# A change to a kernel

A Trainium2 kernel in Tile. Each change is traced through the code before it is run; then its result is given, and at the end why.

## The inputs

From the reference program:

~~~python
kernel_name = 'mk_macaron_d1_jaxref_r4_edfe48'
_drawn_inputs = setup_inputs
def setup_inputs(seed: int=0):
    np.random.seed(seed)
    _w = jnp.asarray
    def _L0_attn_setup():
        import jax, jax.numpy as jnp
        import numpy as np
        B, T, D = (2, 512, 256)
        H = 16
        HD = D // H
        WINDOW = 128
        N_GLOBAL = 1
        SCALE = 1.0 / np.sqrt(HD)
        def _attend_mask(T):
            idx = jnp.arange(T)
            dist = jnp.abs(idx[:, None] - idx[None, :])
            attend = dist <= WINDOW
            glb = idx < N_GLOBAL
            attend = attend | glb[:, None] | glb[None, :]
            return attend
        key = jax.random.key(seed)
        ks = jax.random.split(key, 5)
        scale_w = 1.0 / np.sqrt(D)
        return {'x': jax.random.normal(ks[0], (B, T, D), dtype=jnp.float32), 'Wq': jax.random.normal(ks[1], (D, D), dtype=jnp.float32) * scale_w, 'Wk': jax.random.normal(ks[2], (D, D), dtype=jnp.float32) * scale_w, 'Wv': jax.random.normal(ks[3], (D, D), dtype=jnp.float32) * scale_w, 'Wo': jax.random.normal(ks[4], (D, D), dtype=jnp.float32) * scale_w}
    _L0_attn_in = _L0_attn_setup()
    def _L0_ffn_setup():
        import jax, jax.numpy as jnp
        import numpy as np
        CAPACITY_FACTOR = 1.25
        key = jax.random.key(seed)
        ks = jax.random.split(key, 6)
        B, S, H, E = (4, 1024, 256, 8)
        scale = 1.0 / np.sqrt(H)
        return {'tokens': jax.random.normal(ks[0], (B, S, H), dtype=jnp.float32), 'gate_w': jax.random.normal(ks[1], (E, H), dtype=jnp.float32) * scale, 'w1': jax.random.normal(ks[2], (E, H, H), dtype=jnp.float32) * scale, 'b1': jax.random.normal(ks[3], (E, H), dtype=jnp.float32) * 0.01, 'w2': jax.random.normal(ks[4], (E, H, H), dtype=jnp.float32) * scale, 'b2': jax.random.normal(ks[5], (E, H), dtype=jnp.float32) * 0.01}
    _L0_ffn_in = _L0_ffn_setup()
    _d = {'L0_attn_x': _L0_attn_in['x'], 'L0_attn_Wq': _L0_attn_in['Wq'], 'L0_attn_Wk': _L0_attn_in['Wk'], 'L0_attn_Wv': _L0_attn_in['Wv'], 'L0_attn_Wo': _L0_attn_in['Wo'], 'L0_ffn_gate_w': _L0_ffn_in['gate_w'], 'L0_ffn_w1': _L0_ffn_in['w1'], 'L0_ffn_b1': _L0_ffn_in['b1'], 'L0_ffn_w2': _L0_ffn_in['w2'], 'L0_ffn_b2': _L0_ffn_in['b2']}
    _x0 = _d['L0_attn_x']
    _d['L0_attn_x'] = jax.random.normal(jax.random.fold_in(jax.random.key(seed), 1), (4, 2048, 256), dtype=_x0.dtype)
    del _x0
    return _d
def setup_inputs(seed=0):
    import zlib
    import numpy as np
    out = dict(_drawn_inputs(seed))
    spreads = {}
    factors = {}
    for name, (base, spread) in spreads.items():
        noise = np.random.default_rng([zlib.crc32(name.encode()), seed]).standard_normal(out[name].shape)
        drawn = base * np.exp(spread * noise) if base else spread * noise
        out[name] = jnp.asarray(drawn.astype(out[name].dtype))
    for name, factor in factors.items():
        out[name] = (out[name] * factor).astype(out[name].dtype)
    return out
~~~

## The kernel

This version passes the check below. Parts that the changes do not touch are left out, as marked.

~~~python
from contextlib import ExitStack
import numpy as np
import concourse.bass as bass
import concourse.tile as tile
from concourse import mybir
from concourse.bass import ds
from concourse._compat import with_exitstack
F32 = mybir.dt.float32
F32R = mybir.dt.float32r
I32 = mybir.dt.int32
AF = mybir.ActivationFunctionType
ALU = mybir.AluOpType
AX = mybir.AxisListType
ET = mybir.EngineType
PSUM = bass.MemoryType.PSUM
P = 128
D = 256
H = 16
HD = 16
E = 8
WIN = 128
EPS = 1e-5
SCALE = 0.25
NEG = -1.0e30
ALL = (ET.PE, ET.DVE, ET.Activation, ET.Pool, ET.SP)
C_ID = 0
# ... lines 27 to 32 left out
def constants():
# ... lines 34 to 37 left out
    for h in range(2):
        for j in range(H):
            c[:, C_BD + h * H + j] = (j == 8 * h + p // HD)
    c[:, C_REV:C_REV + E] = E - np.arange(E)
    c[:, C_HM:C_HM + H] = (p[:, None] % H == np.arange(H)[None])
# ... lines 43 to 48 left out
def macaron(ctx: ExitStack, tc: tile.TileContext, x, wq, wk, wqT, wkT, wvT, woT,
            gT, w1T, b1, w2T, b2, cst, out):
    nc = tc.nc
    N = x.shape[0]
    T = 2048
    B = N // T
    NT = N // P
    NCH = N // 512
    CAP = int(1.25 * N / E)
    qD = tc.dram_tile([B * 2 * D, T], F32, name="qD")
    kD = tc.dram_tile([B * 2 * D, T], F32, name="kD")
    qp = tc.dram_tile([B * D, T], F32, name="qp")
# ... lines 61 to 67 stand in the diff
    cs = keep.tile([P, C_N], F32, name="cs")
    nc.sync.dma_start(cs, cst)
    ident = cs[:, C_ID:C_ID + P]
    ones = cs[:, C_ONE:C_ONE + P]
    bdm = cs[:, C_BD:C_BD + 32].rearrange("p (h j) -> p h j", h=2)
# ... lines 73 to 84 stand in the diff
        nc.vector.tensor_tensor(out=l_, in0=src, in1=h_, op=ALU.subtract)
    def kview(w):
        return w.rearrange("(k p) n -> p k n", p=P)
    def layernorm(pool, xt, nt, parts=P, tag=""):
        st = pool.tile([parts, nt, 6], F32, name="st" + tag)
        mv = pool.tile([parts, nt, 2], F32, name="mv" + tag)
        for t in range(nt):
            nc.vector.bn_stats(out=st[:, t, :], in_=xt[:, t, :])
        for t in range(nt):
            nc.vector.bn_aggr(out=mv[:, t, :], in_=st[:, t, :])
        ve = pool.tile([parts, nt], F32, name="ve" + tag)
        r = pool.tile([parts, nt], F32, name="r" + tag)
        tm = pool.tile([parts, nt], F32, name="tm" + tag)
        nc.vector.tensor_scalar(out=ve, in0=mv[:, :, 1], scalar1=EPS, scalar2=None, op0=ALU.add)
        nc.scalar.activation(tm, ve, AF.Ln)
        nc.scalar.activation(r, tm, AF.Exp, scale=-0.5)
        nc.vector.tensor_tensor(out=tm, in0=r, in1=r, op=ALU.mult)
# ... lines 102 to 108 stand in the diff
        return xh
    def mm3(out_, lh, ll, rh, rl, start, stop):
        nc.tensor.matmul(out_, lh, rh, start=start, stop=False)
        nc.tensor.matmul(out_, lh, rl, start=False, stop=False)
        nc.tensor.matmul(out_, ll, rh, start=False, stop=stop)
    class Proj:
        def __init__(self, stack, redo):
            self.redo = redo
            sfx = "r" if redo else ""
            self.w = w = stack.enter_context(tc.tile_pool(name="pw" + sfx, bufs=1))
            self.s = stack.enter_context(tc.tile_pool(name="ps" + sfx, bufs=2))
            self.pp = stack.enter_context(tc.tile_pool(name="pp" + sfx, bufs=1, space=PSUM))
            self.pv = stack.enter_context(tc.tile_pool(name="pv" + sfx, bufs=2, space=PSUM))
            self.pq = stack.enter_context(tc.tile_pool(name="pq" + sfx, bufs=3 if redo else 4, space=PSUM))
            nb = 1 if redo else B
# ... lines 124 to 127 left out
            self.wf = wf = w.tile([P, 2, 776], F32, name="wf")
            wn = w.tile([P, 2, 512], F32, name="wn")
            x0 = w.tile([B, 1, D], F32, name="x0")
            src = x1 if redo else x
            nc.sync.dma_start(x0[:, 0, :], src.rearrange("(b t) d -> b t d", b=B)[:, 0, :])
# ... lines 133 to 142 left out
            pt = self.pq.tile([P, 512], F32, name="qk")
# ... lines 144 to 147 left out
            pr = self.pq.tile([P, 512], F32, name="qk")
# ... lines 149 to 159 left out
            ah = w.tile([P, B, 2, 32], F32R, name="ah")
            al = w.tile([P, B, 2, 32], F32R, name="al")
# ... lines 162 to 175 left out
            else:
                for b in range(B):
                    nc.sync.dma_start(aD[b * P:(b + 1) * P, 0:64], f32(ah[:, b]).rearrange("p k n -> p (k n)"))
                    nc.sync.dma_start(aD[b * P:(b + 1) * P, 64:128], f32(al[:, b]).rearrange("p k n -> p (k n)"))
# ... lines 180 to 183 left out
        def chunk(self, b, cc):
            redo = self.redo
            s = self.s
            tok = ds(b * T + cc * 512, 512)
            crow = ds(b * (4 * P) + cc * P, P)
            cols = ds(cc * 512, 512)
            vb = 0 if redo else b
            xt = s.tile([P, 4, D], F32, name="xt")
            src = x1 if redo else x
            nc.sync.dma_start(xt, src[tok, :].rearrange("(t p) d -> p t d", p=P))
            if not redo:
                nc.gpsimd.dma_start(x1[tok, :].rearrange("(t p) d -> p t d", p=P), xt)
            xh = layernorm(s, xt, 4)
            px = self.pp.tile([P, 2, 512], F32, name="px")
            for t in range(4):
                for k in range(2):
                    nc.tensor.transpose(px[:, k, t * P:(t + 1) * P], xh[:, t, k * P:(k + 1) * P], ident)
            xT_h = s.tile([P, 2, 512], F32R, name="xT_h")
            xT_l = s.tile([P, 2, 512], F32R, name="xT_l")
# ... lines 203 to 211 stand in the diff
                    tk = slice(t * P, (t + 1) * P)
# ... lines 213 to 219 stand in the diff
            for m in range(4):
                pq = self.pq.tile([P, 512], F32, name="qk")
                for k in range(2):
                    mk = slice(m * P, (m + 1) * P)
                    mm3(pq, self.qk_h[:, k, mk], self.qk_l[:, k, mk], xT_h[:, k, :], xT_l[:, k, :],
                        k == 0, k == 1)
                th = s.tile([P, 512], F32R, name="th", bufs=3)
                tl = s.tile([P, 512], F32R, name="tl", bufs=3)
                split(th, tl, pq)
                dst = (qD if m < 2 else kD).rearrange("(b h l d) t -> b l h d t", h=H, l=2, d=HD)
                hs = slice(8 * (m % 2), 8 * (m % 2) + 8)
                for l, tt in enumerate((th, tl)):
                    nc.sync.dma_start(dst[ds(b, 1), l, hs, :, cols], f32(tt))
                if m < 2:
                    tp = s.tile([P, 16, 32], F32, name="tp")
                    nc.gpsimd.tensor_copy(tp, f32(th).rearrange("p (g i) -> p i g", i=16))
                    nc.sync.dma_start(qp[ds(b * D + m * P, P), cols], tp.rearrange("p i g -> p (i g)"))
    def route(pool, psum, lg, name):
        bc = lambda a: a.unsqueeze(2).to_broadcast([P, NT, E])
        bce = lambda a: a.unsqueeze(1).to_broadcast([P, NT, E])
        red = pool.tile([P, NT], F32, name="red")
        pr = pool.tile([P, NT, E], F32, name="pr")
        wt = pool.tile([P, NT, E], F32, name="wt")
        t0 = pool.tile([P, NT, E], F32, name="t0")
        o1 = pool.tile([P, NT, E], F32, name="o1")
        TT = nc.vector.tensor_tensor
        TR = nc.vector.tensor_reduce
        TR(out=red, in_=lg, op=ALU.max, axis=AX.X)
        TT(out=pr, in0=lg, in1=bc(red), op=ALU.subtract)
        nc.scalar.activation(pr, pr, AF.Exp)
        TR(out=red, in_=pr, op=ALU.add, axis=AX.X)
        nc.vector.reciprocal(red, red)
        TT(out=pr, in0=pr, in1=bc(red), op=ALU.mult)
        for k in range(2):
            src = pr if k == 0 else wt
            TR(out=red, in_=src, op=ALU.max, axis=AX.X)
            TT(out=t0, in0=src, in1=bc(red), op=ALU.is_ge)
            TT(out=t0, in0=t0, in1=bce(rev), op=ALU.mult)
            TR(out=red, in_=t0, op=ALU.max, axis=AX.X)
            TT(out=t0 if k else o1, in0=t0, in1=bc(red), op=ALU.is_equal)
            if k == 0:
                nc.vector.scalar_tensor_tensor(out=wt, in0=o1, scalar=-4.0, in1=pr, op0=ALU.mult, op1=ALU.add)
        TT(out=o1, in0=o1, in1=t0, op=ALU.add)
        TT(out=wt, in0=pr, in1=o1, op=ALU.mult)
        cnt = pool.tile([P, E], F32, name="cnt")
        TR(out=cnt, in_=o1.rearrange("p t e -> p e t"), op=ALU.add, axis=AX.X)
        pc = psum.tile([P, E], F32, name="pc")
        nc.tensor.matmul(pc, ones, cnt, start=True, stop=True)
        kp = pool.tile([P, E], F32, name="kp")
        nc.vector.tensor_scalar(out=kp, in0=pc, scalar1=float(CAP), scalar2=None, op0=ALU.is_le)
        fl = pool.tile([1, 1], I32, name="fl")
        TR(out=fl, in_=kp[0:1, :], op=ALU.max, axis=AX.X)
        v = nc.values_load(fl[0:1, 0:1], engines=ALL, min_val=0, max_val=1,
                           skip_runtime_bounds_check_because="a comparison's result, 0 or 1")
        return v, wt, kp
    def ffn(wt, kp, src, dst):
        with ExitStack() as st:
            w = st.enter_context(tc.tile_pool(name="fw", bufs=1))
            s = st.enter_context(tc.tile_pool(name="fs", bufs=1))
            ps = st.enter_context(tc.tile_pool(name="fp", bufs=2, space=PSUM))
# ... lines 280 to 292 left out
            with tc.For_i(0, NT, 1) as i:
# ... lines 294 to 297 left out
                xh = layernorm(s, acc, 1, tag="f")
                px = ps.tile([P, 2, P], F32, name="fx")
                for k in range(2):
                    nc.tensor.transpose(px[:, k, :], xh[:, 0, k * P:(k + 1) * P], ident)
                xT = s.tile([P, 2, P], F32, name="fxT")
                nc.vector.tensor_copy(xT, px)
                for e in range(E):
# ... lines 305 to 310 left out
                                             start=(k == 0), stop=(k == 1))
                        nc.scalar.activation(z[:, f, :], ph[:, f, :], AF.Identity, bias=b1s[:, e, f:f + 1])
                    nc.scalar.activation(ez, z, AF.Exp, scale=-1.0)
                    nc.vector.tensor_scalar(out=ez, in0=ez, scalar1=1.0, scalar2=None, op0=ALU.add)
                    nc.vector.reciprocal(ez, ez)
                    nc.vector.tensor_tensor(out=z, in0=z, in1=ez, op=ALU.mult)
                    py = ps.tile([P, D], F32, name="fy")
                    for k in range(2):
                        nc.tensor.matmul(py, z[:, k, :], w2s[:, e, k, :], start=(k == 0), stop=False)
                    nc.tensor.matmul(py, ones[0:1, :], b2s[:, e, :], start=False, stop=True)
# ... lines 321 to 326 stand in the diff
            pj.chunk(c // 4, c % 4)
# ... lines 328 to 338 stand in the diff
                pj = Proj(st2, True)
                with tc.For_i(0, B, 1) as ib:
                    pj.batch(ib)
                    with tc.For_i(0, 4, 1) as ic:
# ... lines 343 to 369 stand in the diff
        mx_tiles = {}
        ef = {}
        def load_khm(hh, qc):
            b, hf = divmod(hh, 2)
            lo, hi = max(0, 512 * qc - P), min(T, 512 * qc + 640)
            t_ = b2_.tile([P, 768], F32R, name="khm")
            src = kD.rearrange("(b h l d) t -> b l h d t", h=H, l=2, d=HD)[b, 0, 8 * hf:8 * hf + 8, :, lo:hi]
            nc.sync.dma_start(f32(t_[:, lo - (512 * qc - P):hi - (512 * qc - P)]), src)
            kh_tiles[hh, qc] = t_
        def load_bd(hh, sc):
            b, hf = divmod(hh, 2)
            t_ = bd_t[sc % 3]
            src = qp[b * D + hf * P:b * D + (hf + 1) * P, :].rearrange("r (c i g) -> r c i g", c=4, g=32)
            g0 = 16 * (sc % 2)
            for j in range(8):
                r = slice(j * HD, (j + 1) * HD)
                nc.sync.dma_start(f32(t_[r, r, :]), src[r, sc // 2, :, g0:g0 + 16])
        def max_group(hh, g):
            if g == 0:
                load_khm(hh, 0)
                load_bd(hh, 0)
                load_bd(hh, 1)
            if g % 16 == 0 and g // 16 + 2 < 8:
                load_bd(hh, g // 16 + 2)
            if g % 32 == 8 and g < 96:
# ... lines 395 to 440 stand in the diff
            vb = b2_.tile([P, D], F32, name="v0b")
            nc.gpsimd.dma_start(vb, vD[b * 4 * P:b * 4 * P + 1, 0:D].to_broadcast([P, D]))
            v0[b] = vb
            TR = nc.vector.tensor_reduce
            TT = nc.vector.tensor_tensor
            m1 = b2_.tile([P, H], F32, name="m1")
            TR(out=m1, in_=sq[:, b].rearrange("p t h -> p h t"), op=ALU.max, axis=AX.X)
            px = p_x.tile([P, 512], F32, name="px")
            nc.tensor.transpose(px[0:H, 0:P], m1, ident)
            m2 = b2_.tile([H, 1], F32, name="m2")
            TR(out=m2, in_=px[0:H, 0:P], op=ALU.max, axis=AX.X)
            dg = b2_.tile([H, H], F32, name="dg")
            nc.vector.tensor_scalar(out=dg, in0=ident[0:H, 0:H], scalar1=m2, scalar2=None, op0=ALU.mult)
            px = p_x.tile([P, 512], F32, name="px")
            nc.tensor.matmul(px[:, 0:H], ones[0:H, :], dg, start=True, stop=True)
            p0 = b2_.tile([P, 16, H], F32, name="p0", bufs=1)
            TT(out=p0, in0=sq[:, b], in1=px[:, 0:H].unsqueeze(1).to_broadcast([P, 16, H]), op=ALU.subtract)
            nc.scalar.activation(p0, p0, AF.Exp, scale=SCALE)
            TR(out=m1, in_=p0.rearrange("p t h -> p h t"), op=ALU.add, axis=AX.X)
            px = p_x.tile([P, 512], F32, name="px")
# ... lines 461 to 483 stand in the diff
            b, u = divmod(U, 4)
            kt = kp_t[sq_]
            cols = slice(1024 * sq_, 1024 * sq_ + 1024)
            for pr in range(2):
                for s in range(2):
                    r = (b * H + 4 * u + 2 * pr + s) * 32
                    q = 64 * s
                    nc.sync.dma_start(f32(kt[q:q + 32, pr, :]), kD[r:r + 32, cols])
                    nc.sync.dma_start(f32(kt[q + 32:q + 48, pr, :]), kD[r:r + 16, cols])
# ... lines 493 to 499 stand in the diff
                    q = 64 * s
                    nc.sync.dma_start(f32(qt[q:q + 16, pr, :]), qD[r:r + 16, :])
                    nc.sync.dma_start(f32(qt[q + 16:q + 48, pr, :]), qD[r:r + 32, :])
            units[U] = qt
        def load_v(b, c):
            nc.gpsimd.dma_start(vt_t[c][:, :, 0:HD, :].rearrange("p t d h -> p t (d h)"),
                                vD[(4 * b + c) * P:(4 * b + c + 1) * P, :].rearrange("p (t n) -> p t n", t=4))
        def load_m(U):
            b, u = divmod(U, 4)
            qt = f32(units[U])
            for pr in range(2):
                r = b * H + 4 * u + 2 * pr
                nc.sync.dma_start(bass.AP(qt.tensor, qt.offset + 48 * 2 * T + pr * T, [[64 * 2 * T, 2], [1, T]]),
                                  mD[r:r + 2, :])
        pt_tiles = {}
        pv_tiles = {}
        aq = {}
        def scores(U, kb, heads):
            kt = kp_of[U, kb // 8]
            qt = units[U]
            k0 = P * (kb % 8)
            q0 = max(0, P * (kb - 1))
            q1 = min(T, P * (kb + 2))
# ... lines 523 to 536 stand in the diff
            if kb > 0:
                nc.gpsimd.affine_select(out=pt[:, :, 0:P], in_=pt[:, :, 0:P], pattern=[[0, 4], [1, P]],
                                        compare_op=ALU.is_ge, fill=0.0, base=0, channel_multiplier=-1)
            if kb < 15:
                nc.gpsimd.affine_select(out=pt[:, :, 2 * P:3 * P], in_=pt[:, :, 2 * P:3 * P],
                                        pattern=[[0, 4], [-1, P]],
                                        compare_op=ALU.is_ge, fill=0.0, base=0, channel_multiplier=1)
        def values(U, kb):
            pt = pt_tiles.pop(kb)
            vt = vt_t[kb // 4]
            u = U % 4
            q0 = max(0, P * (kb - 1))
            q1 = min(T, P * (kb + 2))
            while q0 < q1:
                qb = q0 // 512
                e = min(q1, 512 * (qb + 1))
                first = kb == max(0, 4 * qb - 1)
                last = kb == min(15, 4 * qb + 4)
                if first:
                    pvt = p_v.tile([P, 512], F32, name="pv")
                    pv_tiles[qb] = pvt
                pv = pv_tiles[qb]
                c0 = q0 - P * (kb - 1)
                for h in range(4):
                    nc.tensor.matmul(pv[32 * h:32 * h + 32, q0 - 512 * qb:e - 512 * qb],
                                     vt[:, kb % 4, :, 4 * u + h], pt[:, h, c0:c0 + e - q0],
                                     start=first, stop=last, skip_group_check=True,
                                     tile_position=(0, 32 * h))
                if last:
                    norm(U, qb)
                q0 = e
# ... lines 568 to 574 stand in the diff
                aq[b, qb] = at
            at = aq[b, qb]
            def body():
                px = p_x.tile([P, 512], F32, name="px")
                for t in range(4):
                    nc.tensor.transpose(px[:, t * P:(t + 1) * P], ps_[:, t * P:(t + 1) * P], ident)
                pxv = px.rearrange("p (t h e) -> p t h e", t=4, h=4)
                e_ = ef[b, qb]
                sl = slice(4 * u, 4 * u + 4)
                TT = nc.vector.tensor_tensor
                lt = b2_.tile([P, 4, 4], F32, name="lt")
                TT(out=lt, in0=pxv[:, :, :, 16], in1=e_[:, :, 0, sl], op=ALU.mult)
                TT(out=lt, in0=lt, in1=e_[:, :, 1, sl], op=ALU.add)
                nc.vector.reciprocal(lt, lt)
                TT(out=e_[:, :, :, sl], in0=e_[:, :, :, sl], in1=lt.unsqueeze(2).to_broadcast([P, 4, 2, 4]),
                   op=ALU.mult)
                bc = lambda a: a.unsqueeze(3).to_broadcast([P, 4, 4, HD])
                TT(out=at[:, :, sl, :], in0=pxv[:, :, :, 0:HD], in1=bc(e_[:, :, 0, sl]), op=ALU.mult)
                tmp = b2_.tile([P, 4, 4, HD], F32, name="tmp")
                vb = v0[b].rearrange("p (e h) -> p h e", e=HD)[:, sl, :]
                nc.gpsimd.tensor_tensor(out=tmp, in0=vb.unsqueeze(1).to_broadcast([P, 4, 4, HD]),
                                        in1=bc(e_[:, :, 1, sl]), op=ALU.mult)
# ... lines 597 to 604 stand in the diff
            def s1():
                at = aq[b, qb].rearrange("p t h e -> p t (h e)")
                if qb == 0 and tp == 0:
                    nc.vector.tensor_copy(aq[b, qb][0:1, 0], o0[b].rearrange("p (e h) -> p h e", e=HD))
                px = p_x.tile([P, 512], F32, name="px")
                pxv = px.rearrange("p (t k n) -> p t k n", t=2, k=2)
                for t in range(2):
                    for k in range(2):
                        nc.tensor.transpose(pxv[:, t, k, :], at[:, 2 * tp + t, k * P:(k + 1) * P], ident)
                ah = b2_.tile([P, 2, 2, P], F32R, name="ah")
                al = b2_.tile([P, 2, 2, P], F32R, name="al")
                split(ah, al, pxv)
                xr = b2_.tile([P, 2, D], F32, name="xr", bufs=1)
                nc.sync.dma_start(xr, x1[tok:tok + 256, :].rearrange("(t p) d -> p t d", p=P))
                stt.update(ah=ah, al=al, xr=xr)
            def s2():
                px = p_x.tile([P, 512], F32, name="px")
                for t in range(2):
# ... lines 623 to 629 stand in the diff
            def s3():
                px = p_x.tile([P, 512], F32, name="px")
                pxv = px.rearrange("p (t k n) -> p t k n", t=2, k=2)
                for t in range(2):
                    for k in range(2):
# ... lines 635 to 651 stand in the diff
        load_q(0)
        for g in range(NG):
            max_group(0, g)
# ... lines 655 to 682 stand in the diff
                    load_q(U + 1)
                    load_k(U + 1, 0)
                if kb == 15 and U + 1 < NU:
                    load_m(U + 1)
# ... lines 687 to 699 stand in the diff
        v, wt, kp = route(rp, rps, LG2, "2")
        with tc.If(v > 0):
            ffn(wt, kp, out, out)
_INS = ['x', 'wq', 'wk', 'wqT', 'wkT', 'wvT', 'woT', 'gT', 'w1T', 'b1', 'w2T', 'b2', 'cst']
def layouts(i):
    a = {k: np.asarray(v) for k, v in i.items()}
    x = a['L0_attn_x']
    d = {
        'x': x.reshape(-1, x.shape[-1]),
        'wq': a['L0_attn_Wq'], 'wk': a['L0_attn_Wk'],
        'wqT': a['L0_attn_Wq'].T, 'wkT': a['L0_attn_Wk'].T,
        'wvT': a['L0_attn_Wv'].T, 'woT': a['L0_attn_Wo'].T,
        'gT': a['L0_ffn_gate_w'].T,
        'w1T': a['L0_ffn_w1'].transpose(0, 2, 1),
        'w2T': a['L0_ffn_w2'].transpose(0, 2, 1),
        'b1': a['L0_ffn_b1'].reshape(E, 2, P).transpose(2, 0, 1),
# ... lines 716 to 719 left out
def kernel(**inputs):
# ... lines 721 to 726 left out
    for name in _INS:
        a = arrays_in[name]
        arrays[f"in_{name}_dram"] = a
        args.append(nc.dram_tensor(f"in_{name}_dram", a.shape, mybir.dt.from_np(a.dtype), kind="ExternalInput").ap())
    args.append(nc.dram_tensor("out_0_dram", (shape[0] * shape[1], shape[2]), F32, kind="ExternalOutput").ap())
# ... lines 732 to 735 left out
~~~

## The check

Each version is built for the chip and then run in the instruction-level simulator with its race detector on. The run must end, and the outputs must be finite and agree with the reference within bounds. A version can fail by a data race, a semaphore race, a deadlock, NaN or inf, wrong values, a read of memory that it has not written, or a refusal by the build. The simulator fills memory that was never written with NaN and refuses most reads of bytes that still belong to an earlier tile. Tile gives a tile its slot at its first write; tiles of one tag take their slots in the order in which the code first writes them, while other ready work may be reordered; a deadlock over slots is found when the kernel is built. The race detector takes semaphore waits and drains, with what follows from them, as order. Queue order serves between TensorE's matmuls and transposes, except in the row-tile case below; on another engine it does not order a compute instruction's write after an earlier compute instruction's read, whatever the distance. It also counts as data races, when nothing orders them, two engines on one PSUM bank and 32-partition quadrant, reads included; two matmuls from different row tiles of one tiling mode into one bank and quadrant; and two Pool instructions in which different Q7 cores both read or both write the same 16 partitions, the cores being counted from each operand's start partition. A wait on an engine's compute instruction covers its earlier compute instructions. Most reads of SBUF or PSUM bytes last written under another tensor's name are refused, padding included.

## Change 1, to the kernel above

~~~diff
--- before.py
+++ after.py
@@ -61,7 +61,7 @@
     vD = tc.dram_tile([NCH * P, 4 * D], F32, name="vD")
     x1 = tc.dram_tile([N, D], F32, name="x1")
     mD = tc.dram_tile([B * H, T], F32, name="mD")
-    gD = tc.dram_tile([NCH * P, 160], F32, name="gD")
+    gD = tc.dram_tile([NCH * P, 128], F32, name="gD")
     aD = tc.dram_tile([B * P, 128], F32, name="aD")
     wD = tc.dram_tile([NT * P, E], F32, name="wD")
     keep = ctx.enter_context(tc.tile_pool(name="keep", bufs=1))
@@ -73,12 +73,12 @@
     rev = cs[:, C_REV:C_REV + E]
     band = cs[:, C_BAND:C_BAND + 272]
     hm = cs[:, C_HM:C_HM + H]
-    gsm = keep.tile([P, NT, 40], F32, name="gsm")
+    gsm = keep.tile([P, NT, 32], F32, name="gsm")
     LG2 = keep.tile([P, NT, E], F32, name="LG2")
     wo_h = keep.tile([P, 2, D], F32R, name="wo_h")
     wo_l = keep.tile([P, 2, D], F32R, name="wo_l")
-    gw_h = keep.tile([P, 2, E], F32R, name="gw_h")
-    gw_l = keep.tile([P, 2, E], F32R, name="gw_l")
+    gw2 = keep.tile([P, 2, 2 * E], F32R, name="gw2")
+    gwz = keep.tile([P, 2, 2 * E], F32R, name="gwz")
     f32 = lambda a: a.bitcast(F32)
     def split(h_, l_, src):
         nc.scalar.copy(h_, src)
@@ -102,7 +102,7 @@
         nc.vector.tensor_tensor(out=tm, in0=tm, in1=ve, op=ALU.mult)
         nc.vector.tensor_scalar(out=tm, in0=tm, scalar1=-0.5, scalar2=1.5, op0=ALU.mult, op1=ALU.add)
         nc.vector.tensor_tensor(out=r, in0=r, in1=tm, op=ALU.mult)
-        xh = pool.tile([parts, nt, D], F32, name="xh" + tag)
+        xh = pool.tile([parts, nt, D], F32, name="xh" + tag, bufs=1 if tag else None)
         for t in range(nt):
             nc.vector.tensor_scalar(out=xh[:, t, :], in0=xt[:, t, :], scalar1=mv[:, t, 0:1],
                                     scalar2=r[:, t:t + 1], op0=ALU.subtract, op1=ALU.mult)
@@ -203,9 +203,10 @@
             split(xT_h, xT_l, px)
             vst = s.tile([P, 4, HD, H], F32, name="vst")
             if redo:
-                gs = s.tile([P, 4, 40], F32, name="gs")
+                gs = s.tile([P, 4, 32], F32, name="gs")
             else:
                 gs = gsm[:, 4 * (4 * b + cc):4 * (4 * b + cc) + 4, :]
+                lg = lg1[:, 4 * (4 * b + cc):4 * (4 * b + cc) + 4, :]
             for t in range(4):
                 pv = self.pv.tile([P, 512], F32, name="pv")
                 for k in range(2):
@@ -213,7 +214,11 @@
                     mm3(pv[:, 0:296], xT_h[:, k, tk], xT_l[:, k, tk], self.vm_h[:, vb, k, :],
                         self.vm_l[:, vb, k, :], k == 0, k == 1)
                 nc.scalar.copy(vst[:, t].rearrange("p d h -> p h d"), pv[:, 0:256].rearrange("p (h d) -> p h d", d=HD))
-                nc.vector.tensor_copy(gs[:, t, :], pv[:, 256:296])
+                if redo:
+                    nc.vector.tensor_copy(gs[:, t, :], pv[:, 264:296])
+                else:
+                    nc.vector.tensor_copy(lg[:, t, :], pv[:, 256:264])
+                    nc.vector.tensor_copy(gs[:, t, :], pv[:, 264:296])
             nc.sync.dma_start(vD[crow, :], vst.rearrange("p t d h -> p (t d h)"))
             if redo:
                 nc.sync.dma_start(gD[crow, :], gs.rearrange("p t n -> p (t n)"))
@@ -321,6 +326,10 @@
                     nc.vector.scalar_tensor_tensor(out=acc[:, 0, :], in0=py, scalar=wti[:, e:e + 1],
                                                    in1=acc[:, 0, :], op0=ALU.mult, op1=ALU.add)
                 nc.sync.dma_start(dst[ds(i * P, P), :], acc[:, 0, :])
+    TABLES = "natural_log_exp_and_others"
+    nc.scalar.preload_act_table_set(TABLES)
+    lgp = ExitStack()
+    lg1 = lgp.enter_context(tc.tile_pool(name="lgp", bufs=1)).tile([P, NT, E], F32, name="lg1")
     with ExitStack() as st:
         pj = Proj(st, False)
         for c in range(NCH):
@@ -328,11 +337,13 @@
         wof = pj.w.tile([P, 2, D], F32, name="wof")
         nc.sync.dma_start(wof, kview(woT))
         split(wo_h, wo_l, wof)
-        split(gw_h, gw_l, pj.wf[:, :, 768:776])
+        nc.vector.memset(f32(gwz), 0.0)
+        split(gw2[:, :, 0:E], gw2[:, :, E:2 * E], pj.wf[:, :, 768:776])
+        nc.scalar.copy(gwz[:, :, 0:E], pj.wf[:, :, 768:776])
     with ExitStack() as st:
         rp = st.enter_context(tc.tile_pool(name="rp", bufs=1))
         rps = st.enter_context(tc.tile_pool(name="rps", bufs=1, space=PSUM))
-        v, wt, kp = route(rp, rps, gsm[:, :, 0:E], "1")
+        v, wt, kp = route(rp, rps, lg1, "1")
         with tc.If(v > 0):
             ffn(wt, kp, x1, x1)
             with ExitStack() as st2:
@@ -343,27 +354,31 @@
                         pj.chunk(ib, ic)
             nc.sync.dma_start(gsm.rearrange("p (c t) n -> p c (t n)", t=4),
                               gD.rearrange("(c p) n -> p c n", p=P))
+    lgp.close()
+    nc.scalar.preload_act_table_set(TABLES)
     with ExitStack() as st:
         bp = st.enter_context(tc.tile_pool(name="bp", bufs=1))
         b2_ = st.enter_context(tc.tile_pool(name="b2_", bufs=2))
         b3_ = st.enter_context(tc.tile_pool(name="b3_", bufs=3))
         p_s = st.enter_context(tc.tile_pool(name="p_s", bufs=3, space=PSUM))
         p_v = st.enter_context(tc.tile_pool(name="p_v", bufs=2, space=PSUM))
-        p_m = st.enter_context(tc.tile_pool(name="p_m", bufs=2, space=PSUM))
-        p_x = st.enter_context(tc.tile_pool(name="p_x", bufs=1, space=PSUM))
+        p_x = st.enter_context(tc.tile_pool(name="p_x", bufs=3, space=PSUM))
         NH = 2 * B
         NG = T // 16
         kp_t = [bp.tile([P, 2, 1024], F32R, name=f"kp{i}") for i in range(2)]
+        qt_t = [bp.tile([P, 2, T], F32R, name=f"qt{i}") for i in range(2)]
         bd_t = [bp.tile([P, P, 16], F32R, name=f"bd{i}") for i in range(3)]
         vt_t = [bp.tile([P, 4, 32, H], F32, name=f"vt{i}") for i in range(4)]
         for t_ in kp_t:
             nc.vector.memset(f32(t_), 1.0)
+        for t_ in qt_t:
+            nc.vector.memset(f32(t_), 0.0)
         for t_ in bd_t:
             nc.gpsimd.memset(f32(t_), 0.0)
         for t_ in vt_t:
             nc.vector.memset(t_[:, :, HD:2 * HD, :], 1.0)
-        s0 = gsm[:, :, 24:40].rearrange("p (b t) h -> p b t h", b=B)
-        sq = gsm[:, :, 8:24].rearrange("p (b t) h -> p b t h", b=B)
+        s0 = gsm[:, :, 16:32].rearrange("p (b t) h -> p b t h", b=B)
+        sq = gsm[:, :, 0:16].rearrange("p (b t) h -> p b t h", b=B)
         nc.vector.memset(s0[:, :, 0, :], NEG)
         nc.vector.memset(s0[0:1, :, 1, :], NEG)
         kh_tiles = {}
@@ -395,46 +410,78 @@
                 load_khm(hh, g // 32 + 1)
             if g % 32 == 0:
                 mxt = b2_.tile([P, 32], F32, name="mx")
-                mx_tiles[hh] = mxt
+                mx_tiles[hh, g // 32] = mxt
             lo = max(0, 16 * g - WIN)
             hi = min(T, 16 * g + 16 + WIN)
             off = lo - (16 * g - WIN)
             n = hi - lo
             k0 = lo - (512 * (g // 32) - P)
-            pm = p_m.tile([P, 512], F32, name="pm")
+            pm = p_x.tile([P, 512], F32, name="px")
             nc.tensor.matmul(pm[:, 0:n], bd_t[g // 16 % 3][:, :, g % 16], kh_tiles[hh, g // 32][:, k0:k0 + n],
                              start=True, stop=True)
             jk = b2_.tile([P, 272], F32, name="jk")
             nc.vector.tensor_tensor_reduce(out=jk[:, 0:n], in0=pm[:, 0:n], in1=band[:, off:off + n], scale=1.0,
                                            scalar=NEG, op0=ALU.add, op1=ALU.max,
-                                           accum_out=mx_tiles[hh][:, g % 32:g % 32 + 1])
+                                           accum_out=mx_tiles[hh, g // 32][:, g % 32:g % 32 + 1])
             if g % 32 == 31:
-                max_finish(hh, g // 32)
+                qc = g // 32
+                def fin1():
+                    max_finish2(hh, qc, max_finish(hh, qc))
+                if hh == 0:
+                    fin1()
+                else:
+                    add_chain([fin1])
         def max_finish(hh, qc):
             b, hf = divmod(hh, 2)
             px = p_x.tile([P, 512], F32, name="px")
-            nc.tensor.transpose(px[0:32, 0:P], mx_tiles[hh], ident)
+            nc.tensor.transpose(px[0:32, 0:P], mx_tiles[hh, qc], ident)
             ng = b2_.tile([32, P], F32R, name="ng")
             nc.scalar.mul(ng, px[0:32, 0:P], -1.0)
             rows = mD[b * H + hf * 8:b * H + hf * 8 + 8, qc * 512:(qc + 1) * 512]
             nc.sync.dma_start(rows.rearrange("h (g i) -> g h i", i=16), f32(ng).rearrange("g (h i) -> g h i", i=16))
+            return rows
+        def max_finish2(hh, qc, rows):
+            b, hf = divmod(hh, 2)
             mr = b2_.tile([8, 512], F32, name="mr", bufs=1)
             nc.sync.dma_start(mr, rows)
-            py = p_x.tile([P, 512], F32, name="px")
-            for t in range(4):
-                nc.tensor.transpose(py[:, t * 8:(t + 1) * 8], mr[:, t * P:(t + 1) * P], ident[0:8, 0:8])
-            if hf == 0:
-                e_ = b2_.tile([P, 4, 2, H], F32, name="ef", bufs=10)
-                ef[b, qc] = e_
-            nm = py[:, 0:32].rearrange("p (t h) -> p t h", t=4)
-            sl = slice(hf * 8, hf * 8 + 8)
-            a = s0[:, b, 4 * qc:4 * qc + 4, sl]
-            e_ = ef[b, qc]
-            mt = b2_.tile([P, 4, 8], F32, name="mt")
-            nc.vector.scalar_tensor_tensor(out=mt, in0=a, scalar=-1.0, in1=nm, op0=ALU.mult, op1=ALU.min)
-            nc.vector.tensor_tensor(out=e_[:, :, 0, sl], in0=mt, in1=nm, op=ALU.subtract)
-            nc.vector.tensor_tensor(out=e_[:, :, 1, sl], in0=mt, in1=a, op=ALU.add)
-            nc.scalar.activation(e_[:, :, :, sl], e_[:, :, :, sl], AF.Exp, scale=SCALE)
+            def f():
+                py = p_x.tile([P, 512], F32, name="px")
+                for t in range(4):
+                    nc.tensor.transpose(py[:, t * 8:(t + 1) * 8], mr[:, t * P:(t + 1) * P], ident[0:8, 0:8])
+                if hf == 0:
+                    e_ = b2_.tile([P, 4, 2, H], F32, name="ef", bufs=10)
+                    ef[b, qc] = e_
+                nm = py[:, 0:32].rearrange("p (t h) -> p t h", t=4)
+                sl = slice(hf * 8, hf * 8 + 8)
+                a = s0[:, b, 4 * qc:4 * qc + 4, sl]
+                e_ = ef[b, qc]
+                mt = b2_.tile([P, 4, 8], F32, name="mt")
+                nc.vector.scalar_tensor_tensor(out=mt, in0=a, scalar=-1.0, in1=nm, op0=ALU.mult, op1=ALU.min)
+                nc.vector.tensor_tensor(out=e_[:, :, 0, sl], in0=mt, in1=nm, op=ALU.subtract)
+                nc.vector.tensor_tensor(out=e_[:, :, 1, sl], in0=mt, in1=a, op=ALU.add)
+                nc.scalar.activation(e_[:, :, :, sl], e_[:, :, :, sl], AF.Exp, scale=SCALE)
+            if hh == 0:
+                f()
+            else:
+                add_chain([f], wait=3)
+        chains = []
+        now = [0]
+        def add_chain(stages, wait=1, gap=2, lane=None):
+            chains.append([now[0] + wait, list(stages), gap, lane])
+            chains.sort(key=lambda c: c[3] is not None)
+        def run_chain():
+            lanes = set()
+            for ch in chains:
+                if ch[3] in lanes:
+                    continue
+                if ch[3] is not None:
+                    lanes.add(ch[3])
+                if ch[0] <= now[0]:
+                    ch[1].pop(0)()
+                    ch[0] = now[0] + ch[2]
+                    if not ch[1]:
+                        chains.remove(ch)
+                    return
         o0 = {}
         v0 = {}
         def token0(b):
@@ -461,23 +508,34 @@
             nc.tensor.matmul(px[:, 32:32 + H], ones, m1, start=True, stop=True)
             rl = b2_.tile([P, H], F32, name="rl")
             nc.vector.reciprocal(rl, px[:, 32:32 + H])
-            px = p_x.tile([P, 512], F32, name="px")
-            for k in range(2):
-                for t in range(16):
-                    nc.tensor.matmul(px[:, k * H:(k + 1) * H], vt_t[t // 4][:, t % 4, 8 * k:8 * k + 8, :].rearrange("p d h -> p (d h)"), p0[:, t, :],
-                                     start=(t == 0), stop=(t == 15))
-            ot = b2_.tile([P, 2, H], F32, name="ot")
-            TT(out=ot, in0=px[:, 0:32].rearrange("p (k h) -> p k h", k=2),
-               in1=rl.unsqueeze(1).to_broadcast([P, 2, H]), op=ALU.mult)
-            TT(out=ot, in0=ot, in1=hm.unsqueeze(1).to_broadcast([P, 2, H]), op=ALU.mult)
-            oc = b2_.tile([P, 2], F32, name="oc")
-            TR(out=oc, in_=ot, op=ALU.add, axis=AX.X)
-            px = p_x.tile([P, 512], F32, name="px")
-            for k in range(2):
-                nc.tensor.transpose(px[0:1, k * P:(k + 1) * P], oc[:, k:k + 1], ident)
-            orow = b2_.tile([1, D], F32, name="orow")
-            nc.vector.tensor_copy(orow, px[0:1, 0:D])
-            o0[b] = orow
+            hold = {}
+            def part(i):
+                def f():
+                    if i == 0:
+                        px = p_x.tile([P, 512], F32, name="px")
+                        hold[0] = px
+                    px = hold[0]
+                    for t in range(4 * (i % 4), 4 * (i % 4) + 4):
+                        k = i // 4
+                        nc.tensor.matmul(px[:, k * H:(k + 1) * H],
+                                         vt_t[t // 4][:, t % 4, 8 * k:8 * k + 8, :].rearrange("p d h -> p (d h)"),
+                                         p0[:, t, :], start=(t == 0), stop=(t == 15))
+                return f
+            def fin():
+                px = hold[0]
+                ot = b2_.tile([P, 2, H], F32, name="ot")
+                TT(out=ot, in0=px[:, 0:32].rearrange("p (k h) -> p k h", k=2),
+                   in1=rl.unsqueeze(1).to_broadcast([P, 2, H]), op=ALU.mult)
+                TT(out=ot, in0=ot, in1=hm.unsqueeze(1).to_broadcast([P, 2, H]), op=ALU.mult)
+                oc = b2_.tile([P, 2], F32, name="oc")
+                TR(out=oc, in_=ot, op=ALU.add, axis=AX.X)
+                px = p_x.tile([P, 512], F32, name="px")
+                for k in range(2):
+                    nc.tensor.transpose(px[0:1, k * P:(k + 1) * P], oc[:, k:k + 1], ident)
+                orow = b2_.tile([1, D], F32, name="orow")
+                nc.vector.tensor_copy(orow, px[0:1, 0:D])
+                o0[b] = orow
+            add_chain([part(i) for i in range(8)] + [fin], gap=1, lane="t")
         units = {}
         kp_of = {}
         def load_k(U, sq_):
@@ -493,7 +551,7 @@
             kp_of[U, sq_] = kt
         def load_q(U):
             b, u = divmod(U, 4)
-            qt = b2_.tile([P, 2, T], F32R, name="qp_")
+            qt = qt_t[U % 2]
             for pr in range(2):
                 for s in range(2):
                     r = (b * H + 4 * u + 2 * pr + s) * 32
@@ -523,14 +581,14 @@
             o = q0 - P * (kb - 1)
             n = q1 - q0
             if 0 in heads:
-                ptile = b3_.tile([P, 4, 384], F32, name="pt")
+                ptile = b3_.tile([P, 4, 384], F32, name="pt", bufs=4)
                 pt_tiles[kb] = ptile
             pt = pt_tiles[kb]
             for h in heads:
                 pr, s = divmod(h, 2)
                 ss = p_s.tile([P, 512], F32, name="ss")
-                nc.tensor.matmul(ss[:, 0:n], kt[64 * s:64 * s + 49, pr, k0:k0 + P],
-                                 qt[64 * s:64 * s + 49, pr, q0:q1], start=True, stop=True)
+                nc.tensor.matmul(ss[:, 0:n], kt[64 * s:64 * s + 64, pr, k0:k0 + P],
+                                 qt[64 * s:64 * s + 64, pr, q0:q1], start=True, stop=True)
                 nc.scalar.activation(pt[:, h, o:o + n], ss[:, 0:n], AF.Exp, scale=SCALE)
         def mask(kb):
             pt = pt_tiles[kb]
@@ -568,7 +626,7 @@
         def norm(U, qb):
             b, u = divmod(U, 4)
             pv = pv_tiles.pop(qb)
-            ps_ = b2_.tile([P, 512], F32, name="pvs")
+            ps_ = b2_.tile([P, 512], F32, name="pvs", bufs=1)
             nc.vector.tensor_copy(ps_, pv)
             if u == 0:
                 at = b2_.tile([P, 4, H, HD], F32, name="aq", bufs=5)
@@ -597,8 +655,8 @@
                 nc.gpsimd.tensor_tensor(out=at[:, :, sl, :], in0=at[:, :, sl, :], in1=tmp, op=ALU.add)
                 if u == 3:
                     for tp in range(2):
-                        todo.extend(out_stages(b, qb, tp))
-            todo.append(body)
+                        add_chain(out_stages(b, qb, tp), gap=1, lane="o")
+            add_chain([body])
         def out_stages(b, qb, tp):
             tok = b * T + qb * 512 + tp * 256
             stt = {}
@@ -623,7 +681,7 @@
                     for k in range(2):
                         mm3(px[:, t * D:(t + 1) * D], stt["ah"][:, t, k, :], stt["al"][:, t, k, :],
                             wo_h[:, k, :], wo_l[:, k, :], k == 0, k == 1)
-                x2 = b2_.tile([P, 2, D], F32, name="x2")
+                x2 = b2_.tile([P, 2, D], F32, name="x2", bufs=1)
                 nc.vector.tensor_tensor(out=x2, in0=px.rearrange("p (t d) -> p t d", t=2), in1=stt["xr"], op=ALU.add)
                 nc.gpsimd.dma_start(out[tok:tok + 256, :].rearrange("(t p) d -> p t d", p=P), x2)
                 stt["xh"] = layernorm(b2_, x2, 2, tag="o")
@@ -635,17 +693,27 @@
                         nc.tensor.transpose(pxv[:, t, k, :], stt["xh"][:, t, k * P:(k + 1) * P], ident)
                 ah = b2_.tile([P, 2, 2, P], F32R, name="ah")
                 al = b2_.tile([P, 2, 2, P], F32R, name="al")
-                split(ah, al, pxv)
+                split(ah.rearrange("p k t n -> p t k n"), al.rearrange("p k t n -> p t k n"), pxv)
                 stt.update(ah=ah, al=al)
             def s4():
                 px = p_x.tile([P, 512], F32, name="px")
+                for k in range(2):
+                    nc.tensor.matmul(px[0:16, 0:256], gw2[:, k, :], stt["ah"][:, k].rearrange("p t n -> p (t n)"),
+                                     start=(k == 0), stop=False)
+                for k in range(2):
+                    nc.tensor.matmul(px[0:16, 0:256], gwz[:, k, :], stt["al"][:, k].rearrange("p t n -> p (t n)"),
+                                     start=False, stop=(k == 1))
+                gt = b2_.tile([16, 256], F32, name="gt")
+                nc.vector.tensor_copy(gt, px[0:16, 0:256])
+                stt["gt"] = gt
+            def s5():
+                px = p_x.tile([P, 512], F32, name="px")
                 for t in range(2):
-                    for k in range(2):
-                        mm3(px[:, t * E:(t + 1) * E], stt["ah"][:, t, k, :], stt["al"][:, t, k, :],
-                            gw_h[:, k, :], gw_l[:, k, :], k == 0, k == 1)
-                nc.vector.tensor_copy(LG2[:, tok // P:tok // P + 2, :], px[:, 0:2 * E].rearrange("p (t e) -> p t e", e=E))
-            return [s1, s2, s3, s4]
-        todo = []
+                    nc.tensor.transpose(px[:, t * 16:(t + 1) * 16], stt["gt"][:, t * P:(t + 1) * P], ident[0:16, 0:16])
+                nc.vector.tensor_reduce(out=LG2[:, tok // P:tok // P + 2, :],
+                                        in_=px[:, 0:32].rearrange("p (t l e) -> p t e l", t=2, l=2),
+                                        op=ALU.add, axis=AX.X)
+            return [s1, s2, s3, s4, s5]
         for c in range(4):
             load_v(0, c)
         load_k(0, 0)
@@ -655,28 +723,34 @@
         load_m(0)
         token0(0)
         NU = 4 * B
-        pend = None
+        pend = []
         for U in range(NU):
             b, u = divmod(U, 4)
             hh = U // 2
             for kb in range(16):
                 stp = (U % 2) * 16 + kb
-                lo_, hi_ = (min(NG, (stp + i) * NG // 28) for i in (0, 1))
+                lo_, hi_ = (min(NG, (stp + i) * NG // 26) for i in (0, 1))
                 gl = list(range(lo_, hi_)) if hh + 1 < NH else []
-                scores(U, kb, [0, 1])
-                if pend is not None:
-                    values(*pend)
-                for g in gl[:2]:
-                    max_group(hh + 1, g)
-                scores(U, kb, [2, 3])
+                gl = [lambda g=g: max_group(hh + 1, g) for g in gl]
+                scores(U, kb, [0])
+                if gl:
+                    gl.pop(0)()
+                scores(U, kb, [1])
+                if gl:
+                    gl.pop(0)()
+                if len(pend) == 2:
+                    values(*pend.pop(0))
+                scores(U, kb, [2])
+                if gl:
+                    gl.pop(0)()
+                run_chain()
+                scores(U, kb, [3])
                 mask(kb)
-                pend = (U, kb)
-                if todo:
-                    todo.pop(0)()
-                for g in gl[2:]:
-                    max_group(hh + 1, g)
-                if todo and u != 3:
-                    todo.pop(0)()
+                pend.append((U, kb))
+                for g in gl:
+                    g()
+                run_chain()
+                now[0] += 1
                 if kb == 1:
                     load_k(U, 1)
                 if kb == 9 and U + 1 < NU:
@@ -687,13 +761,15 @@
                 if u == 3 and b + 1 < B and kb in (5, 9, 13):
                     load_v(b + 1, kb // 4 - 1)
                 if u == 0 and b > 0:
-                    if kb == 0:
+                    if kb == 2:
                         load_v(b, 3)
-                    if kb == 2:
                         token0(b)
-        values(*pend)
-        while todo:
-            todo.pop(0)()
+        for pd in pend:
+            values(*pd)
+        while chains:
+            run_chain()
+            run_chain()
+            now[0] += 1
     with ExitStack() as st:
         rp = st.enter_context(tc.tile_pool(name="rp2", bufs=1))
         rps = st.enter_context(tc.tile_pool(name="rps2", bufs=1, space=PSUM))
~~~

### Trace

**Step 1. Hunks in order.**
- `gD` and `gsm` shrink from 40 to 32 columns per tile. `gw_h`/`gw_l` become `gw2` and `gwz`, each [P,2,16] F32R.
- Tagged `layernorm` calls take `xh` with `bufs=1`.
- `chunk`: logits go to `lg1`, and columns 264:296 go to `gs`.
- `preload_act_table_set(TABLES)` appears twice. Pool `lgp` with `lg1` is opened before the projections and closed before attention.
- `gwz` is zeroed, then half filled. `route` reads `lg1`.
- Tag `pm` is merged into `p_x` with 3 banks. `qt_t` is two persistent tiles, zeroed. The `s0` and `sq` offsets move.
- `max_finish` is split. `add_chain`/`run_chain` replace `todo`. `token0` is cut into 8 parts and `fin`.
- `pt` gets 4 slots; `pvs` and `x2` get 1. Scores contract over 64 rows instead of 49.
- s3 stores k before t; s4 is rewritten and s5 is new. `pend` holds two entries, and the divisor 28 becomes 26.

**Step 2. Column arithmetic.** Formerly `sq` was gsm 8:24, that is pv 264:280, and `s0` was 24:40, that is pv 280:296. Now gsm column 0 is pv 264, so `sq` 0:16 is pv 264:280 and `s0` 16:32 is pv 280:296. A redo row of `gD` is 4·32 = 128, and the gsm view `p c (t n)` is also 128. These agree.

**Step 3. `lg1` writers.** `lg = lg1[:, 4 * (4 * b + cc)...]` is written for t = 0..3 in each non-redo chunk. NCH = 16 chunks cover 64 rows, which is NT. The first chunk (b=0, cc=0) writes 0:4 and the last (b=3, cc=3) writes 60:64. `route` reads after all of them, and `redo` never touches `lg`. `lgp` encloses the inner stacks, so the pools close in nested order. `lg1` adds 2 KiB while `gsm` loses 2 KiB.

**Step 4. Scores over 64 rows.** Are rows 49..63 of both operands written? `kt` is memset to 1.0 on all rows; loads replace q..q+47, so 48..63 stay 1. `qt_t` is memset to 0.0; `load_q` writes q..q+47 and `load_m` writes rows 48 and 112 (`48 * 2 * T`, step `64 * 2 * T`, matching row size 2·T). Rows 49..63 and 113..127 remain 0, so each adds 1·0. They are finite and written under the same name.

**Step 5. Reuse of `qt_t`.** At kb=9 of U, `load_q(U + 1)` overwrites `qt_t[(U+1)%2]`, last read by scores of U-1, which are earlier in the code. Tile tracks WAR through access history, and `load_m` at kb=15 follows the same way. The hand-made AP names `qt.tensor`, so its rows are in that history.

**Step 6. PSUM.** Banks: 3 + 2 + 3 = 8, and a tile is one 2 KiB bank. Can the held `token0` bank deadlock? It stays live from part 0 to the first multiply of `fin`. The parts need `p0`, `vt_t` and that bank only, none of which waits on a later px, so even strict rotation lets them run and release it. The two other slots serve tiles whose readers come in the same stage. Within the bank, k=0 (parts 0..3, t = 0..15) ends before k=1 starts with `start=(t == 0)`. The PSUM page of the Trainium skill says `first_mm` clears bits and not data, so the finished k=0 columns survive.

**Step 7. Chain timing.** Could `load_m` run before its rows are traced? g=127 falls at stp 25, since 26·128//26 = 128. `fin1` is due at stp 26 and, having no lane, sorts ahead of laned chains; two calls a step put it by about 28. `load_m(U + 1)` comes at stp 31. `f` is due three steps after `fin1`, near 30, and the first `body` needing that `ef` is about seven steps into the next unit. For hh = 0 all of it runs inline.

**Step 8. Python list handling.** `body` calls `add_chain` inside `run_chain`, which appends and sorts while the loop iterates. The loop returns directly after the stage, so no altered iteration continues. The closing `while chains` advances `now[0]`, so every due time arrives.

**Step 9. `pend` of two.** At U, kb=0 the list is [(U-1,14),(U-1,15)], so 14 is consumed; at kb=1, 15; at kb=2, (U,0). Keys 14 and 15 of `pt_tiles` are popped before U writes them. Live `pt` tiles: three, with 4 slots. `vt_t[3]` is reloaded at kb=2, after (U-1,15) at kb=1; `vt_t[0]` at kb=5 follows values(·,3) in that same step; `vt_t[1]` at kb=9 follows values(·,7). These orders hold, and `token0` follows `load_v(b, 3)`. The tail loop consumes the last two.

**Step 10. Single slots.** `pvs`: norms fall at values 4, 8, 12, 15, the closest three steps apart; `body` is laneless and due after one step. `x2` and `xh` live in s2 to s3, and lane "o" keeps chains serial. `aq` has 5 slots: eight chains at about four steps each finish `aq[b,0]` near step 15 of u=3, and `aq[b+1,1]` is first written about ten steps into the next unit. `mr` is read by `f` some three steps after its load, before the next `fin1` about six steps on.

**Step 11. s3 to s5.** The tile is (k,t,n) and the split writes through `p k t n -> p t k n`, matching pxv's t,k,n. In s4, rows 0:8 get gh·ah + gh·al and rows 8:16 get gl·ah + 0·al. One accumulation group, N=256, 16 partitions. s5 transposes [16,128] to [128,16] twice, and the reduce over l of `p t e l` sums the two halves: the former three products. One PSUM input, SBUF output. `gwz` is fully zeroed before the copy into 0:E, and `gw2` is filled by the split; both are keep tiles that outlive the pools.

**Step 12. Space and new builder names.** Attention changes: pt +6 KiB; gt +2 KiB; xh, x2, pvs −2 KiB each; gsm −2 KiB; qt equal at 32 KiB. Growth is about nothing. `natural_log_exp_and_others` is a set the ScalarE page names as holding exp and ln, with copy and identity in every set. The Trainium skill does not say how `preload_act_table_set` is built, nor that `bufs=None` means the default; both are left unjudged.

**Step 13. Weighing.** No fault has followed from the printed lines. The riskiest new access is the 64-row read of `qt_t`, closed by `nc.vector.memset(f32(t_), 0.0)`; next is the held px bank, closed by parts that need no further slot. The forecast is a pass, with residual doubt on the preload call and slot scheduling.

Verdict before the run: it passes the check (chance of passing: 80 in 100).

### Result

The version passed the check.

## Why change 1 passed

A near version deadlocked:

~~~text
DeadlockException: Deadlock detected!
Tile v0b_14300 (needed by I-14301, InstDMACopy from kernel.py::488) is waiting for a slot of tag 'v0b' (without tag= or offset=, a tile's tag is its name) of pool 'b2_' (bufs=2); all of that tag's slots are held by v0b_10704, v0b_7108.
Tile pvs_7620 (needed by I-7621, InstTensorCopy from kernel.py::629) is waiting for a slot of tag 'pvs' (without tag= or offset=, a tile's tag is its name) of pool 'b2_' (bufs=1); all of that tag's slots are held by pvs_7339.
[cut]
~~~

From that version to this one:

~~~diff
--- before.py
+++ after.py
@@ -469,4 +469,5 @@
         def add_chain(stages, wait=1, gap=2, lane=None):
             chains.append([now[0] + wait, list(stages), gap, lane])
+            chains.sort(key=lambda c: c[3] is not None)
         def run_chain():
             lanes = set()
@@ -535,5 +536,5 @@
                 nc.vector.tensor_copy(orow, px[0:1, 0:D])
                 o0[b] = orow
-            add_chain([part(i) for i in range(8)] + [fin], gap=1)
+            add_chain([part(i) for i in range(8)] + [fin], gap=1, lane="t")
         units = {}
         kp_of = {}
~~~

One stuck place in the near version's message is `pvs`, cut to `bufs=1`. `norm` writes it and only `body`, queued by `add_chain([body])`, reads it. The rule, from the check's text and the message: the slot is free only after its last reader, and tiles of one tag are first written in code order.

Traced from the code for U=4: `norm` runs at kb=6 (values 4) and kb=10 (values 8), and `body` is due at kb=7. `token0(1)`, called at the end of kb=2 after `now[0] += 1`, queues nine stages with `gap=1`, due from kb=4 to kb=12. Without the sort and lane "t", those stages and the older "o" chains stand before `body` and can take both `run_chain` calls of a step. `body` then falls behind the second `norm`.

The near version's message fits: `pvs_7620` waits for the slot held by `pvs_7339`, and `v0b`, also read by `body`, is stuck. That these are the two U=4 norms is likely, from ids soon after `v0b_7108`; the rest of the message is cut off.

`chains.sort(key=lambda c: c[3] is not None)` with `lane="t"` puts `body` before every laned chain, so it runs at about kb=7, before kb=10.

On a chip. No chip run of this version is shown, and a pass in the simulator leaves that open.

The trace in hindsight. Steps 7 and 10 bear on it: laneless chains sort "ahead of laned chains", `body` is laneless, and the closest norms are three steps apart. Those counts recompute. One statement in step 7 is false, harmlessly: the `f` that follows g=127 fills `ef[b, 3]`, and `body` reads `ef[b, qb]`, so the first `body` to need it is that of qb=3, due at kb=2 of the unit after, about 18 steps on; the `body` seven steps in reads `ef[b, 0]`, which comes from g=31. The margin is wider than step 7 says.

The account is incomplete: step 6 clears `token0` only for its held bank, and no step counts its nine `gap=1` stages against `body`. Step 13 ranks the `qt_t` read as riskiest, though the near run's message names `pvs`.

Step 5 guesses that the hand-made AP stands in Tile's history. Step 12 left `preload_act_table_set` and `bufs=None` open; the pass settles that both build, and that these slots suffice.

To carry over. When work that reads a single-slot tile is deferred to a queue, count the queue's calls per step against every chain ahead of it, and check that the reader is issued before the code's next write of that tag.
